# A change to a kernel

A Trainium2 kernel in Tile. Each change is traced through the code before it is run; then its result is given, and at the end why.

## The inputs

From the reference program:

~~~python
kernel_name = 'mk_perceiver_d2_seqx_r4_c8f04e'
~~~

The reference program's inputs, by name, type and shape:

~~~text
x: float32 [2, 256, 256]
ctx_1024: float32 [2, 4096, 256]
mask_1x1xSxS2_ik0: int32 [1, 1, 256, 4096]
L0_attn_W_DQ: float32 [256, 32]
L0_attn_b_DQ: float32 [32]
L0_attn_W_UQ: float32 [32, 1024]
L0_attn_b_UQ: float32 [1024]
L0_attn_W_DKV: float32 [256, 32]
L0_attn_b_DKV: float32 [32]
L0_attn_W_UK: float32 [32, 1024]
L0_attn_b_UK: float32 [1024]
L0_attn_W_UV: float32 [32, 1024]
L0_attn_b_UV: float32 [1024]
L0_attn_W_QR: float32 [32, 256]
L0_attn_b_QR: float32 [256]
L0_attn_W_KR: float32 [256, 32]
L0_attn_b_KR: float32 [32]
L0_attn_W_O: float32 [1024, 256]
L0_attn_b_O: float32 [256]
L0_ffn_gate_w: float32 [8, 256]
L0_ffn_we_gate: float32 [8, 256, 688]
L0_ffn_we_up: float32 [8, 256, 688]
L0_ffn_we_down: float32 [8, 688, 256]
L0_ffn_sw_gate: float32 [256, 688]
L0_ffn_sw_up: float32 [256, 688]
L0_ffn_sw_down: float32 [688, 256]
L1_xattn_w_out: float32 [256, 256]
L1_xattn_b_out: float32 [256]
L1_attn_Wq: float32 [256, 256]
L1_attn_bq: float32 [256]
L1_attn_Wk: float32 [256, 256]
L1_attn_bk: float32 [256]
L1_attn_Wv: float32 [256, 256]
L1_attn_bv: float32 [256]
L1_ffn_sim_matrix: float32 [256, 16]
L1_ffn_gates: float32 [16]
L1_ffn_q_proj: float32 [16, 256, 64]
L1_ffn_k_proj: float32 [16, 256, 64]
L1_ffn_v_proj: float32 [16, 256, 64]
L1_ffn_o_proj: float32 [16, 64, 256]
~~~

## The kernel

This version passes the check below. Parts that the changes do not touch are left out, as marked.

~~~python
import math
from contextlib import ExitStack
import concourse.bass as bass
import concourse.tile as tile
from concourse import mybir
from concourse.masks import make_identity
from concourse._compat import with_exitstack
F32 = mybir.dt.float32
BF16 = mybir.dt.bfloat16
I32 = mybir.dt.int32
AF = mybir.ActivationFunctionType
ALU = mybir.AluOpType
AX = mybir.AxisListType
PSUM = bass.MemoryType.PSUM
P = 128
B, S, D = 2, 256, 256
NT = 4
S2 = 4096
NKC = S2 // P
NEG = -1e20
@with_exitstack
def tile_perceiver(ctx: ExitStack, tc: tile.TileContext, t):
    nc = tc.nc
    def pool(es, name, bufs, space=None):
        kw = {} if space is None else {"space": space}
        return es.enter_context(tc.tile_pool(name=name, bufs=bufs, **kw))
    cst = pool(ctx, "cst", 1)
    until_xattn = ExitStack()
    big = pool(until_xattn, "big", 1)
    turn = [0]
    def evac(out, in_):
# ... lines 32 to 34 left out
        else:
            nc.scalar.copy(out, in_)
    def bcast(ap, n):
        return ap.unsqueeze(len(ap.shape)).to_broadcast(list(ap.shape) + [n])
    x = cst.tile([P, NT, D], F32, name="x")
    xn = cst.tile([P, NT, D], F32, name="xn")
    xnT = cst.tile([P, 2, NT * P], F32, name="xnT")
    nc.sync.dma_start(x, t["x"].rearrange("b (q p) d -> p (b q) d", p=P))
    V = big.tile([P, B * NKC, 16 * 17 + 16], F32, name="V")
    Vh = V[:, :, 0 : 16 * 17].rearrange("p n (h w) -> p n h w", w=17)
    nc.gpsimd.memset(V[:, :, 16 * 17 :], 0.0)
    for n in range(0, B * NKC, 32):
        nc.gpsimd.memset(Vh[:, n : n + 32, :, 16:17], 1.0)
    ident = cst.tile([P, P], F32, name="ident")
    make_identity(nc, ident)
    identb = cst.tile([P, P], BF16, name="identb")
    nc.vector.tensor_copy(identb, ident)
    eps = cst.tile([P, 1], F32, name="eps")
    nc.gpsimd.memset(eps, 1e-5)
    ones = cst.tile([P, P], F32, name="ones")
    nc.gpsimd.memset(ones, 1.0)
    upper = cst.tile([P, P], F32, name="upper")
    nc.gpsimd.affine_select(
        out=upper, in_=ones, compare_op=ALU.is_ge, fill=0.0, base=0,
        pattern=[[1, P]], channel_multiplier=-1,
    )
    falling = cst.tile([P, 16], F32, name="falling")
    nc.gpsimd.iota(falling, pattern=[[-1, 16]], base=16, channel_multiplier=0, allow_small_or_imprecise_dtypes=True)
    def layernorm_stats(mv, sm, tt):
        st = sm.tile([P, 6], F32, name="st", bufs=2)
        nc.vector.bn_stats(st, x[:, tt, :])
        nc.vector.bn_aggr(mv[:, tt, :], st)
    def layernorm_T(es, tag, scale_rows=None, mv=None):
        sm = pool(es, f"ln_{tag}", 1)
        pt = pool(es, f"lnp_{tag}", 2, PSUM)
        if mv is None:
            mv = sm.tile([P, NT, 2], F32, name="mv")
            for tt in range(NT):
                layernorm_stats(mv, sm, tt)
        rstd = sm.tile([P, NT], F32, name="rstd")
        nc.scalar.activation(rstd, mv[:, :, 1], AF.Sqrt, bias=eps)
        nc.vector.reciprocal(rstd, rstd)
        for tt in range(NT):
            nc.vector.tensor_scalar(
                xn[:, tt, :], x[:, tt, :], mv[:, tt, 0:1], rstd[:, tt : tt + 1],
                op0=ALU.subtract, op1=ALU.mult,
            )
            if scale_rows is not None:
                nc.vector.tensor_scalar_mul(xn[:, tt, :], xn[:, tt, :], scale_rows[:, tt % 2 : tt % 2 + 1])
        transpose_tokens(pt, xnT, xn)
    def transpose_tokens(pt, dst, src, name="ps_t"):
        for k in range(2):
            ps = pt.tile([P, NT * P], F32, name=name)
            for tt in range(NT):
                nc.tensor.transpose(
                    ps[:, tt * P : (tt + 1) * P], src[:, tt, k * P : (k + 1) * P], ident
                )
            evac(dst[:, k, :], ps)
# ... lines 93 to 99 stand in the diff
            nc.vector.reduce_max(top, v, axis=AX.X)
            nc.vector.tensor_tensor(s, v, bcast(top, n), ALU.is_equal)
            nc.vector.tensor_tensor(s, s, rank, ALU.mult)
            nc.vector.reduce_max(top, s, axis=AX.X)
# ... lines 104 to 116 stand in the diff
            nc.sync.dma_start(
                ct, t["ctxT"][e].rearrange("(k p) f -> p k f", p=P)[:, :, fb * FB : (fb + 1) * FB]
            )
            n0 = e * NKC + fb * (FB // P)
            cn = ctp.tile([P, FB // P, D], F32, name="cn")
            nc.sync.dma_start(
                cn,
                t["ctx"][e, fb * FB : (fb + 1) * FB, :].rearrange("(n p) d -> p n d", p=P),
            )
            for j in range(FB // P):
                nc.gpsimd.tensor_copy(Vh[:, n0 + j, :, 0:16], cn[:, j, :].rearrange("p (h w) -> p h w", w=16))
            return ct, cn
        cts = {(0, 0): load_ctx(0, 0)}
        with ExitStack() as es1:
            layernorm_T(es1, "a")
        pp = pool(es, "ph", 3, PSUM)
        pa = pool(es, "pacc", 2, PSUM)
# ... lines 134 to 137 left out
        for j, at, n in ((0, 0, "DQ"), (0, 64, "DQ"), (1, 0, "DKV"), (1, 64, "KR")):
            nc.gpsimd.dma_start(
                w1[:, j, :, at : at + 32], t[f"L0_attn_W_{n}"].rearrange("(k p) c -> p k c", p=P)
            )
            nc.gpsimd.dma_start(b1[at : at + 32, j : j + 1], t[f"L0_attn_b_{n}"].unsqueeze(1))
        nc.vector.memset(b1[32:33, :], 1.0)
        nc.vector.memset(b1[96:97, 0:1], 1.0)
        bDKV = wm.tile([P, 32], F32, name="bDKV")
        nc.gpsimd.dma_start(bDKV, t["L0_attn_b_DKV"].partition_broadcast(P))
        wO = wm.tile([P, 8, D], F32, name="wO")
        nc.gpsimd.dma_start(wO, t["L0_attn_W_O"].rearrange("(h p) c -> p h c", p=P))
        wup = wm.tile([33, 3, 1024], F32, name="wup")
        for j, n in enumerate(("UQ", "UK", "UV")):
            nc.gpsimd.dma_start(wup[0:32, j, :], t[f"L0_attn_W_{n}"])
            nc.gpsimd.dma_start(wup[32:33, j, :], t[f"L0_attn_b_{n}"].unsqueeze(0))
        wqr = wm.tile([33, 256], F32, name="wqr")
        nc.gpsimd.dma_start(wqr[0:32, :], t["L0_attn_W_QR"])
# ... lines 155 to 160 stand in the diff
        bO = wm.tile([P, D], F32, name="bO")
        nc.gpsimd.dma_start(bO, t["L0_attn_b_O"].partition_broadcast(P))
        def mla_weights(pp):
            for j in range(3):
                pw = pp.tile([P, 2, D], F32, name="ph")
                pv = pw.rearrange("p a b -> p (a b)").rearrange("p (h c) -> p h c", c=64)
                for h in range(8):
                    nc.tensor.transpose(pv[:, h, 0:33], wup[:, j, h * P : (h + 1) * P], ident[0:33, 0:33])
                evac(up[:, j, :, 0:33], pv[:, :, 0:33])
            pm = pp.tile([P, 2, D], F32, name="ph")
            pmv = pm.rearrange("p a b -> p (a b)").rearrange("p (h c) -> p h c", c=64)
            for h in range(8):
                nc.tensor.matmul(
                    pmv[0:33, h, :], lhsT=up[:, 1, h, 0:33], rhs=up[:, 0, h, :], start=True, stop=True
                )
            for h in range(8):
                nc.tensor.matmul(
                    pmv[64:96, h, 0:33], lhsT=wqr[:, h * 32 : (h + 1) * 32], rhs=ident[0:33, 0:33],
                    start=True, stop=True,
                )
            nc.vector.tensor_copy(M[0:33], pmv[0:33])
            nc.scalar.copy(M[64:96, :, 0:33], pmv[64:96, :, 0:33])
            pn = pp.tile([P, 2, D], F32, name="ph")
            for h in range(8):
                j = h % 4
                nc.tensor.matmul(
                    pn[32 * j : 32 * j + 32, h // 4, :], lhsT=up[:, 2, h, 0:32], rhs=wO[:, h, :],
                    start=True, stop=True,
                )
            nc.vector.tensor_copy(N4, pn)
            rows = ctp.tile([P, 2, FB], F32, name="ct")[:, 0, :].rearrange("p (h q) -> p h q", q=P)
            nc.scalar.copy(rows, bcast(up[:, 2, :, 32], P))
            pb = pp.tile([P, 2, D], F32, name="ph")
# ... lines 194 to 199 stand in the diff
            for j in range(2):
                for qb in range(2):
                    nc.tensor.matmul(
                        acc[e][qb],
                        lhsT=g[:, j, qb * P : (qb + 1) * P],
                        rhs=cn[:, fc % 8 + j, :],
                        start=(fc + j == 0),
                        stop=(fc + j == NKC - 1),
                    )
            if fc + 2 == NKC:
                for qb in range(2):
                    xs = x[:, e * 2 + qb, :]
                    nc.vector.tensor_add(xs, acc[e][qb], xs)
        waiting = None
        for e, fc in pairs:
            fb = fc // 8
            if fc % 8 == 0:
                nxt = (e, fb + 1) if fb + 1 < 4 else (e + 1, 0)
                if nxt[0] < B:
                    cts[nxt] = load_ctx(*nxt)
            if fc == 0:
                acc[e] = [pa.tile([P, D], F32, name=f"acc{qb}") for qb in range(2)]
            ct, cn = cts[(e, fb)]
            ph = pp.tile([P, 2, D], F32, name="ph")
            for j in range(2):
                for k in range(2):
                    f0 = (fc % 8 + j) * P
                    nc.tensor.matmul(
                        ph[:, j, :], lhsT=ct[:, k, f0 : f0 + P], rhs=xnT[:, k, e * D : (e + 1) * D],
                        start=(k == 0), stop=(k == 1),
                    )
            g = gp.tile([P, 2, D], F32, name="g")
            nc.scalar.activation(g, ph, AF.Gelu_apprx_tanh)
# ... lines 233 to 239 stand in the diff
            layernorm_T(es1, "b")
        wk = pool(es, "mla", 1)
        wk2 = pool(es, "mla2", 2)
        p_sc = pool(es, "mla_s", 4, PSUM)
        p_t = pool(es, "mla_t", 2, PSUM)
        p_u = pool(es, "mla_u", 1, PSUM)
        p_j = pool(es, "mla_j", 1, PSUM)
        scale = 1.0 / math.sqrt(128 + 32)
        cq = wk.tile([P, NT * P], F32, name="cq")
        ck_ = wk.tile([P, NT * P], F32, name="ck_")
        nc.gpsimd.memset(cq[96:128, :], 0.0)
        for j, (dst, m) in enumerate(((ck_, 96), (cq, 97))):
            jj = 1 - j
            pc = p_sc.tile([P, 512], F32, name="sc")
            for k in range(2):
                nc.tensor.matmul(
                    pc[0:m, :], lhsT=w1[:, jj, k, 0:m], rhs=xnT[:, k, :], start=(k == 0), stop=(k == 1)
                )
            nc.vector.tensor_scalar_add(dst[0:m, :], pc[0:m, :], b1[0:m, jj : jj + 1])
        ckv = wk.tile([P, NT, 32], F32, name="ckv")
        pk = p_j.tile([P, NT, 32], F32, name="pj")
        for tt in range(NT):
            for k in range(2):
                nc.tensor.matmul(
                    pk[:, tt, :], lhsT=xnT[:, k, tt * P : (tt + 1) * P], rhs=w1[:, 1, k, 0:32],
                    start=(k == 0), stop=(k == 1),
                )
        nc.vector.tensor_add(ckv, pk, bDKV.unsqueeze(1).to_broadcast([P, NT, 32]))
        G = wk.tile([P, 4, NT * P], F32, name="G")
        def keys_of(p):
            pg = p_sc.tile([P, 512], F32, name="sc")
            for j in range(2):
                nc.tensor.matmul(
                    pg[64 * j : 64 * j + 64, :], lhsT=M[:, 2 * p + j, :], rhs=ck_[0:96, :], start=True, stop=True
                )
            nc.scalar.copy(G[:, p, :], pg)
        def scores(b, p):
            scs = [p_sc.tile([P, 2, S], F32, name="sc") for _ in range(2)]
            for qb in range(2):
                for j in range(2):
                    q0 = b * S + qb * P
                    nc.tensor.matmul(
                        scs[j][:, qb, :], lhsT=cq[64 * j : 64 * j + 64, q0 : q0 + P],
                        rhs=G[64 * j : 64 * j + 64, p, b * S : (b + 1) * S], start=True, stop=True,
                    )
            prs = []
            for j in range(2):
                sc = scs[j]
                mx = wk2.tile([P, 2], F32, name="mx")
                nc.vector.reduce_max(mx, sc, axis=AX.X)
                nc.vector.tensor_scalar_mul(mx, mx, -scale)
                pr = wk2.tile([P, 2, S], F32, name="pr", bufs=4)
                den = wk2.tile([P, 2], F32, name="den")
                for qb in range(2):
                    nc.scalar.activation(
                        pr[:, qb, :], sc[:, qb, :], AF.Exp, bias=mx[:, qb : qb + 1], scale=scale,
                        accum_out=den[:, qb : qb + 1],
                    )
                nc.vector.reciprocal(den, den)
                nc.vector.tensor_tensor(pr, pr, bcast(den, S), ALU.mult)
# ... lines 300 to 302 left out
        uT = wk.tile([P, B, 2, S], F32, name="uT")
        def values(b, p, prs):
            grp = p // 2
            if p % 2 == 0:
                pus[b, grp] = p_u.tile([P, S], F32, name="pu")
            pu = pus[b, grp]
            prTs = []
            for j in range(2):
                pT = p_t.tile([P, 2, S], F32, name="pT")
                for kb in range(2):
                    for qb in range(2):
                        nc.tensor.transpose(
                            pT[:, kb, qb * P : (qb + 1) * P], prs[j][:, qb, kb * P : (kb + 1) * P], ident
                        )
                prT = wk2.tile([P, 2, S], F32, name="prT", bufs=4)
                nc.scalar.copy(prT, pT)
                prTs.append(prT)
            for kb in range(2):
                for j in range(2):
                    r = 32 * ((p % 2) * 2 + j)
                    nc.tensor.matmul(
                        pu[r : r + 32, :], lhsT=ckv[:, 2 * b + kb, :], rhs=prTs[j][:, kb, :],
                        start=(kb == 0), stop=(kb == 1),
                    )
            if p % 2:
                nc.vector.tensor_copy(uT[:, b, grp, :], pu)
        def project_out(b):
            for qb in range(2):
                tt = b * 2 + qb
                px = p_j.tile([P, D], F32, name="pj")
                for grp in range(2):
                    nc.tensor.matmul(
                        px, lhsT=uT[:, b, grp, qb * P : (qb + 1) * P], rhs=N4[:, grp, :],
                        start=(grp == 0), stop=(grp == 1),
                    )
                nc.vector.tensor_add(x[:, tt, :], px, x[:, tt, :])
        for tt in range(NT):
            nc.vector.tensor_add(x[:, tt, :], x[:, tt, :], bO)
        keys_of(0)
        held = None
        for b in range(B):
            for p in range(4):
                prs = scores(b, p)
                if b == 0 and p + 1 < 4:
                    keys_of(p + 1)
                if held:
                    values(*held)
                    if held[1] == 3:
                        project_out(held[0])
                held = (b, p, prs)
# ... lines 353 to 379 stand in the diff
            nc.sync.dma_start(wg, srcs[0].rearrange("(k p) f -> p k f", p=P))
            nc.sync.dma_start(wu, srcs[1].rearrange("(k p) f -> p k f", p=P))
# ... lines 382 to 398 stand in the diff
                    pl[:, tt, :], lhsT=xnT[:, k, tt * P : (tt + 1) * P], rhs=gw[:, k, :],
                    start=(k == 0), stop=(k == 1),
                )
        prob = sm.tile([P, NT, 8], F32, name="prob")
        red = sm.tile([P, NT], F32, name="red")
        nc.vector.reduce_max(red, pl, axis=AX.X)
        nc.vector.tensor_tensor(prob, pl, bcast(red, 8), ALU.subtract)
        nc.scalar.activation(prob, prob, AF.Exp)
# ... lines 407 to 503 stand in the diff
    bq = wh.tile([P, 3, 2], F32, name="bq")
    dft = wh.tile([P, 2, D], F32, name="dft")
    gates = wh.tile([P, 16], F32, name="gates")
    with ExitStack() as es:
        sm = pool(es, "xa", 2)
        wk = pool(es, "xa1", 1)
        UNITS = [(b, h) for b in range(B) for h in range(16)]
        KEYS = 5
        kbuf = []
        for i in range(KEYS):
            kt_ = wk.tile([P, 1024], F32, name=f"keys{i}")
            nc.gpsimd.memset(kt_, 1.0)
# ... lines 516 to 527 left out
        wo = wk.tile([P, 2, D], F32, name="wo")
        nc.sync.dma_start(wo, t["w_outT"].rearrange("(k p) c -> p k c", p=P))
        bo = wk.tile([P, D], F32, name="bo")
        nc.gpsimd.dma_start(bo, t["L1_xattn_b_out"].partition_broadcast(P))
        stack = wk.tile([P, 32], F32, name="stack")
        for g in range(4):
            nc.vector.tensor_copy(stack[32 * g : 32 * g + 32, :], ident[32 * g : 32 * g + 32, 32 * g : 32 * g + 32])
        q0 = wk.tile([P, 4, S], F32, name="q0")
        nc.gpsimd.memset(q0, 0.0)
        npad = []
        for i in range(2):
            n_ = wk.tile([P, 2, 4, 32], F32, name=f"npad{i}")
            nc.gpsimd.memset(n_, 0.0)
            npad.append(n_)
        with ExitStack() as es1:
            layernorm_T(es1, "d", scale_rows=anyq)
        def load_queries(u, queues):
# ... lines 545 to 548 left out
            for g in range(4):
                queues[g % len(queues)].dma_start(
                    q0[32 * g : 32 * g + 16, u % 4, :], xnT[p0 : p0 + 16, h // 8, b * S : (b + 1) * S]
# ... lines 552 to 554 left out
        for j, n in enumerate("qkv"):
            nc.sync.dma_start(wq[:, j], t[f"W{n}T"].rearrange("(k p) e -> p k e", p=P))
            with nc.allow_non_contiguous_dma(reason="biases by channel"):
# ... lines 558 to 560 left out
        p_s = pool(es, "xa_s", 2, PSUM)
        p_e = pool(es, "xa_e", 3, PSUM)
        p_a = pool(es, "xa_a", 1, PSUM)
        pa = p_a.tile([P, S], F32, name="pav")
        ao = wk.tile([P, NT, D], F32, name="ao")
        LEAD = 12
        mxs, q1s = {}, {}
        def max_mms(i):
            u, s = divmod(i, 8)
            b, h = UNITS[u]
            qb, c, gp = s // 4, (s // 2) % 2, s % 2
            if s == 0:
                load_keys(u + 2)
                load_queries(u + 2, (nc.sync,))
                mxs[u] = sm.tile([P, 2, 4], F32, name="mx", bufs=3)
            pm = p_s.tile([P, 2, 512], F32, name="pm")
            for j in range(2):
                g = 2 * gp + j
                nc.tensor.matmul(
                    pm[:, j, :], lhsT=q0[32 * g : 32 * g + 32, u % 4, qb * P : (qb + 1) * P],
# ... lines 581 to 583 left out
            view = maskN[:, qb, :].rearrange("p (g c k) -> p g c k", g=4, c=2)[:, 2 * gp : 2 * gp + 2, c, :]
# ... lines 585 to 592 left out
        def queries(u):
            b, h = UNITS[u]
            pt = p_e.tile([P, 512], F32, name="pe")[:, 0:S]
# ... lines 596 to 606 left out
        def combine(u, av):
            b, h = UNITS[u]
            pt = p_e.tile([P, 512], F32, name="pe")
# ... lines 610 to 619 left out
        held = []
# ... lines 621 to 623 left out
        for T in range(-LEAD, n_steps + 4):
            i = T + LEAD
            tiles = []
            if 0 <= T < n_steps:
# ... lines 628 to 630 left out
                for g in gs:
                    pe = p_e.tile([P, 512], F32, name="pe")
                    kt = g * 8 + 2 * tp
# ... lines 634 to 692 left out
        for n0 in (0, 8):
# ... lines 694 to 705 left out
        for tt in range(NT):
# ... lines 707 to 741 left out
    with ExitStack() as es:
        wk = pool(es, "ha", 1)
# ... lines 744 to 760 left out
        ps = pool(es, "ha_p", 6, PSUM)
        ps2 = pool(es, "ha_c", 2, PSUM)
# ... lines 763 to 823 left out
        def running_sum(b):
            pc = ps2.tile([P, 2, D], F32, name="pc")
# ... lines 826 to 829 left out
        def back(b, pc, qn):
# ... lines 831 to 835 left out
            pt = ps.tile([P, 2, S], F32, name="pf")
# ... lines 837 to 840 left out
            nc.scalar.copy(zT, pt)
            po = ps.tile([P, 2, D], F32, name="pf")
# ... lines 843 to 850 left out
            for tt in (2 * b, 2 * b + 1):
                layernorm_stats(mvf, wk, tt)
# ... lines 853 to 867 left out
        pg = ps.tile([P, 2, D], F32, name="pf")
        for k in range(2):
            nc.tensor.matmul(pg[:, 0, 0:16], lhsT=ones, rhs=sims[:, k, :], start=(k == 0), stop=(k == 1))
        rs = wl.tile([P, 16], F32, name="rs")
        nc.scalar.activation(rs, pg[:, 0, 0:16], AF.Sqrt)
# ... lines 873 to 875 left out
        nc.vector.tensor_mul(sims, sim, rs.unsqueeze(1).to_broadcast([P, 2, 16]))
    with ExitStack() as es:
        with ExitStack() as es1:
            layernorm_T(es1, "f", mv=mvf)
        wk = pool(es, "me", 1)
        wk2 = pool(es, "me2", 2)
        pb = pool(es, "me_p", 2, PSUM)
        pa = pool(es, "me_a", 4, PSUM)
        E = 16
        sq = wk2.tile([P, D], F32, name="sq2")
        rn = wk.tile([P, NT], F32, name="rn")
        for tt in range(NT):
            nc.scalar.activation(sq, xn[:, tt, :], AF.Square, accum_out=rn[:, tt : tt + 1])
        nc.scalar.activation(rn, rn, AF.Sqrt)
        early = wk.tile([P, 1], F32, name="early")
# ... lines 891 to 893 left out
        select = wk.tile([E, E, 64], F32, name="select")
        nc.gpsimd.tensor_copy(select, bcast(ident[0:E, 0:E], 64))
        selectf = select.rearrange("e f d -> e (f d)")
        causal = wk.tile([P, 2, S], F32, name="causal")
        nc.gpsimd.memset(causal, 0.0)
        nc.gpsimd.affine_select(
            out=causal, in_=causal, compare_op=ALU.is_ge, fill=-1e30, base=0,
            pattern=[[P, 2], [-1, S]], channel_multiplier=1,
        )
        pg = pa.tile([P, 2, S], F32, name="pa")
        for tt in range(NT):
            for k in range(2):
                nc.tensor.matmul(
                    pg[:, 0, tt * E : (tt + 1) * E], lhsT=xnT[:, k, tt * P : (tt + 1) * P], rhs=sims[:, k, :],
                    start=(k == 0), stop=(k == 1),
                )
        lg = wk.tile([P, NT, E], F32, name="lg")
        nc.vector.tensor_tensor(
            lg, pg[:, 0, 0 : NT * E].rearrange("p (t e) -> p t e", e=E), bcast(rn, E), ALU.mult
        )
        nc.vector.tensor_tensor(lg, lg, sig.unsqueeze(1).to_broadcast([P, NT, E]), ALU.subtract)
        rw = wk.tile([P, NT, E], F32, name="rw")
        nc.vector.tensor_scalar_max(rw, lg, 0.0)
        red = wk.tile([P, NT], F32, name="red2")
# ... lines 918 to 924 stand in the diff
        nc.vector.reduce_max(none, mask, axis=AX.X)
        nc.vector.tensor_scalar(none, none, -1.0, 1.0, op0=ALU.mult, op1=ALU.add)
        nc.vector.tensor_mul(sel, sel, bcast(none, E))
        nc.vector.tensor_add(mask, mask, sel)
        nc.vector.tensor_mul(rw, rw, mask)
        nc.vector.reduce_sum(red, rw, axis=AX.X)
        nc.vector.reciprocal(red, red)
        nc.vector.tensor_mul(rw, rw, bcast(red, E))
        qkv = wk.tile([P, NT, 4, 64], F32, name="qkv")
        def project(tt, j):
            pp = pb.tile([P, 1024], F32, name="pp")
            for hf in range(2):
                for k in range(2):
                    nc.tensor.matmul(
                        pp[:, hf * 512 : (hf + 1) * 512], lhsT=xnT[:, k, tt * P : (tt + 1) * P],
                        rhs=proj[:, j, k, hf * 512 : (hf + 1) * 512], start=(k == 0), stop=(k == 1),
                    )
            pw = wk2.tile([P, 1024], F32, name="pw", bufs=3)
            nc.vector.tensor_tensor(
                pw.rearrange("p (e d) -> p e d", d=64), pp.rearrange("p (e d) -> p e d", d=64),
                bcast(rw[:, tt, :], 64), ALU.mult,
            )
            if (tt, j) == (NT - 1, 2):
                nc.vector.reduce_sum(qkv[:, tt, j, :], pw.rearrange("p (e d) -> p d e", d=64), axis=AX.X)
                nc.scalar.copy(qkv[:, tt, 3, :], qkv[:, tt, 2, :])
                return
            for n in (512, 256, 128):
                nc.gpsimd.tensor_tensor(pw[:, 0:n], pw[:, 0:n], pw[:, n : 2 * n], ALU.add)
            for d in (j, 3) if j == 2 else (j,):
                nc.gpsimd.tensor_tensor(qkv[:, tt, d, :], pw[:, 0:64], pw[:, 64:128], ALU.add)
        def attention(b):
            tts = (2 * b, 2 * b + 1)
            pt = pa.tile([P, 2, S], F32, name="pa")
            for j in range(2):
                for n, tt in enumerate(tts):
                    nc.tensor.transpose(pt[0:64, j, n * P : (n + 1) * P], qkv[:, tt, j, :], ident)
            qkT = wk2.tile([64, 2, S], F32, name="qkT")
            nc.scalar.copy(qkT, pt[0:64])
# ... lines 963 to 970 left out
            for n in range(2):
                nc.vector.tensor_tensor_reduce(
                    out=sc[:, n, :], in0=psc[:, n, :], in1=causal[:, n, :], scale=1.0, scalar=-3.0e38,
                    op0=ALU.add, op1=ALU.max, accum_out=mx[:, n : n + 1],
# ... lines 975 to 984 left out
            nc.vector.tensor_tensor(pr, pr, bcast(den, S), ALU.mult)
            pt = pa.tile([P, 2, S], F32, name="pa")
            for n, tt in enumerate(tts):
                nc.tensor.transpose(pt[0:E, 0, n * P : (n + 1) * P], rw[:, tt, :], ident)
            rwT = wk2.tile([E, S], F32, name="rwT")
            nc.scalar.copy(rwT, pt[0:E, 0, :])
            R = wk2.tile([P, 8, S], F32, name="R")
            for h in range(2):
                pR = pb.tile([P, 1024], F32, name="pp")
# ... lines 994 to 999 left out
                nc.scalar.copy(R[:, 4 * h : 4 * h + 4, :].rearrange("p n q -> p (n q)"), pR)
            yield
            pt = pa.tile([P, 2, S], F32, name="pa")
# ... lines 1003 to 1013 left out
            at = wk2.tile([P, S], F32, name="at")
# ... lines 1015 to 1029 left out
        for tt in range(2):
# ... lines 1031 to 1033 left out
        for tt in range(2, NT):
# ... lines 1035 to 1039 left out
        for _ in attention(1):
# ... lines 1041 to 1083 left out
~~~

## The check

Each version is built for the chip and then run in the instruction-level simulator with its race detector on. The run must end, and the outputs must be finite and agree with the reference within bounds. A version can fail by a data race, a semaphore race, a deadlock, NaN or inf, wrong values, a read of memory that it has not written, or a refusal by the build. The simulator fills memory that was never written with NaN and refuses most reads of bytes that still belong to an earlier tile. Tile gives a tile its slot at its first write; tiles of one tag take their slots in the order in which the code first writes them, while other ready work may be reordered; a deadlock over slots is found when the kernel is built.

## Change 1, to the kernel above

~~~diff
--- before.py
+++ after.py
@@ -93,7 +93,8 @@
     def chosen_two(sm, vals, n, tag, far):
         rank = falling[:, 0:n].unsqueeze(1).to_broadcast([P, NT, n])
         top = sm.tile([P, NT], F32, name=f"top{tag}")
-        sel = [sm.tile([P, NT, n], F32, name=f"sel{tag}{i}") for i in range(2)]
+        both = sm.tile([P, 2, NT, n], F32, name=f"sel{tag}")
+        sel = [both[:, i] for i in range(2)]
         rest = sm.tile([P, NT, n], F32, name=f"rest{tag}")
         for i, v in enumerate((vals, rest)):
             s = sel[i]
@@ -104,13 +105,28 @@
             nc.vector.tensor_tensor(s, s, bcast(top, n), ALU.is_equal)
             if i == 0:
                 nc.vector.scalar_tensor_tensor(rest, s, -far, vals, op0=ALU.mult, op1=ALU.add)
-        nc.vector.tensor_add(sel[0], sel[0], sel[1])
-        return sel[0]
+        return both
+    maskN = big.tile([P, 2, S2], BF16, name="maskN")
+    maskA = big.tile([P, 4, S], BF16, name="maskA")
+    maskM = big.tile([P, 28, S], I32, name="maskM")
+    anyq = big.tile([P, 2], F32, name="anyq")
+    anyb = big.tile([P, S], BF16, name="anyb")
+    def step_tiles(s):
+        return (2 - 2 * (s % 2), 3 - 2 * (s % 2)), s // 2
+    added_tiles = sorted(step_tiles(s)[0][1] * 8 + 2 * step_tiles(s)[1] for s in (1, 5))
+    by_vector = [step_tiles(s)[0][0] * 8 + 2 * step_tiles(s)[1] for s in (0, 3, 6)]
+    ADDED = {kt: 2 * n for n, kt in enumerate(added_tiles)}
+    KEPT = {kt: 2 * n for n, kt in enumerate(k for k in range(0, NKC, 2) if k not in ADDED)}
+    TILES, ALWAYS = 15, 9
+    dr = pool(ctx, "dram", 1, bass.MemoryType.DRAM)
+    xnd = dr.tile([NT * P, D], F32, name="xnd")
+    eod = dr.tile([TILES * P, D], F32, name="eod")
     mla = ExitStack()
     wm = pool(mla, "mla_w", 1)
     with ExitStack() as es:
         ctp = pool(es, "ctp", 2)
         gp = pool(es, "gp", 3)
+        mp = pool(es, "mask_i", 1)
         FB = 1024
         def load_ctx(e, fb):
             ct = ctp.tile([P, 2, FB], F32, name="ct")
@@ -155,6 +171,10 @@
         nc.gpsimd.dma_start(wqr[32:33, :], t["L0_attn_b_QR"].unsqueeze(0))
         up = wm.tile([P, 3, 8, 64], F32, name="up")
         nc.vector.memset(up, 0.0)
+        nc.scalar.dma_start(
+            eod[ALWAYS * P :, :].rearrange("(n p) d -> p n d", p=P),
+            up.rearrange("p a h c -> p (a h c)").rearrange("p (n d) -> p n d", d=D),
+        )
         M = wm.tile([96, 8, 64], F32, name="M")
         nc.vector.memset(M, 0.0)
         N4 = wm.tile([P, 2, D], F32, name="N4")
@@ -194,6 +214,41 @@
             for h in range(8):
                 nc.tensor.matmul(pb[:, 0, :], lhsT=rows[:, h, :], rhs=wO[:, h, :], start=(h == 0), stop=(h == 7))
             nc.vector.tensor_add(bO, pb[:, 0, :], bO)
+        anyp = mp.tile([P, 2, 8], F32, name="anyp")
+        def mask_part(i, pp):
+            if i < 16:
+                qb, c = i // 8, i % 8
+                mi = mp.tile([P, 512], I32, name="mi")
+                nc.sync.dma_start(mi, t["mask"][0, 0, qb * P : (qb + 1) * P, c * 512 : (c + 1) * 512])
+                dst = maskN[:, qb, c * 512 : (c + 1) * 512]
+                nc.vector.tensor_scalar(dst, mi, 0.0, NEG, op0=ALU.is_equal, op1=ALU.mult)
+                nc.vector.reduce_max(anyp[:, qb, c : c + 1], dst, axis=AX.X)
+            elif i == 16:
+                nc.vector.reduce_max(anyq, anyp, axis=AX.X)
+                nc.vector.tensor_scalar(anyq, anyq, NEG / 2, None, op0=ALU.is_gt)
+                rows = mp.tile([P, 2, P], F32, name="anyrows")
+                nc.vector.tensor_copy(rows, bcast(anyq, P))
+                pq = pp.tile([P, 2, D], F32, name="ph")
+                for qb in range(2):
+                    nc.tensor.matmul(
+                        pq[:, 0, qb * P : (qb + 1) * P], lhsT=rows[:, qb, :], rhs=ident, start=True, stop=True
+                    )
+                    nc.vector.tensor_scalar_mul(maskN[:, qb, :], maskN[:, qb, :], anyq[:, qb : qb + 1])
+                nc.vector.tensor_copy(anyb, pq[:, 0, :])
+            else:
+                kt = 2 * (i - 17)
+                mi = mp.tile([P, 512], I32, name="mi")
+                v = mi.rearrange("p (n q) -> p n q", q=S)
+                nc.sync.dma_start(v, t["maskT"][kt * P : (kt + 2) * P, :].rearrange("(n p) q -> p n q", p=P))
+                rows = anyb.unsqueeze(1).to_broadcast([P, 2, S])
+                if kt in ADDED:
+                    dst = maskA[:, ADDED[kt] : ADDED[kt] + 2, :]
+                    nc.vector.scalar_tensor_tensor(dst, v, 0.0, rows, op0=ALU.is_equal, op1=ALU.mult)
+                    nc.vector.tensor_scalar(dst, dst, NEG, None, op0=ALU.mult)
+                else:
+                    dst = maskM[:, KEPT[kt] : KEPT[kt] + 2, :]
+                    nc.vector.scalar_tensor_tensor(dst, v, 0.0, rows, op0=ALU.is_equal, op1=ALU.mult)
+                    nc.vector.tensor_scalar(dst, dst, -1.0, 1.0, op0=ALU.mult, op1=ALU.add)
         pairs = [(e, fc) for e in range(B) for fc in range(0, NKC, 2)]
         acc = {}
         def second(e, fc, g, cn):
@@ -233,7 +288,9 @@
             if waiting:
                 second(*waiting)
             waiting = (e, fc, g, cn)
+            mask_part(e * 16 + fc // 2, pp)
         second(*waiting)
+        mask_part(32, pp)
         mla_weights(pp)
     with ExitStack() as es:
         with ExitStack() as es1:
@@ -353,27 +410,18 @@
         values(*held)
         project_out(1)
     mla.close()
-    maskN = big.tile([P, 2, S2], BF16, name="maskN")
-    maskA = big.tile([P, 4, S], BF16, name="maskA")
-    maskM = big.tile([P, 28, S], I32, name="maskM")
-    anyq = big.tile([P, 2], F32, name="anyq")
-    anyb = big.tile([P, S], BF16, name="anyb")
-    def step_tiles(s):
-        return (2 - 2 * (s % 2), 3 - 2 * (s % 2)), s // 2
-    added_tiles = sorted(step_tiles(s)[0][1] * 8 + 2 * step_tiles(s)[1] for s in (1, 5))
-    by_vector = [step_tiles(s)[0][0] * 8 + 2 * step_tiles(s)[1] for s in (0, 3, 6)]
-    ADDED = {kt: 2 * n for n, kt in enumerate(added_tiles)}
-    KEPT = {kt: 2 * n for n, kt in enumerate(k for k in range(0, NKC, 2) if k not in ADDED)}
     with ExitStack() as es:
         wp = pool(es, "moe_w", 2)
         DF = 688
         NC6 = 6
         size = [P] * 5 + [DF - 5 * P]
         def load_expert(e):
-            if e < 8:
-                srcs = [t[f"L0_ffn_we_{n}"][e] for n in ("gate", "up", "down")]
+            if e is None:
+                srcs = [t[f"L0_ffn_sw_{n}"] for n in ("gate", "up", "down")]
             else:
-                srcs = [t[f"L0_ffn_sw_{n}"] for n in ("gate", "up", "down")]
+                srcs = [
+                    t[f"L0_ffn_we_{n}"][bass.ds(e, 1)].rearrange("e a b -> (e a) b") for n in ("gate", "up", "down")
+                ]
             wg = wp.tile([P, 2, DF], F32, name="wg")
             wu = wp.tile([P, 2, DF], F32, name="wu")
             wd = wp.tile([P, NC6, D], F32, name="wd")
@@ -382,17 +430,83 @@
             nc.sync.dma_start(wd[:, 0:5, :], srcs[2][0 : 5 * P, :].rearrange("(c p) h -> p c h", p=P))
             nc.sync.dma_start(wd[0 : size[5], 5, :], srcs[2][5 * P : DF, :])
             return wg, wu, wd
-        experts = [8, 0, 1, 2, 3, 4, 5, 6, 7]
-        loaded = {e: load_expert(e) for e in experts[:2]}
+        shared = load_expert(None)
         with ExitStack() as es1:
             layernorm_T(es1, "c")
+        nc.sync.dma_start(xnd.rearrange("(n p) d -> p n d", p=P), xn)
         sm = pool(es, "moe_s", 1)
         hp = pool(es, "moe_h", 2)
-        ps = pool(es, "moe_p", 2, PSUM)
+        ps = pool(es, "moe_p", 1, PSUM)
+        ps2 = pool(es, "moe_q", 2, PSUM)
+        steps = sm.tile([P, 4], F32, name="steps")
+        nc.gpsimd.iota(steps, pattern=[[P, 4]], base=0, channel_multiplier=0, allow_small_or_imprecise_dtypes=True)
+        place = sm.tile([P, P], F32, name="place")
+        nc.gpsimd.iota(place, pattern=[[1, P]], base=1, channel_multiplier=0, allow_small_or_imprecise_dtypes=True)
+        tiles = sm.tile([P, TILES], F32, name="tiles")
+        nc.gpsimd.iota(tiles, pattern=[[1, TILES]], base=0, channel_multiplier=0, allow_small_or_imprecise_dtypes=True)
+        token = sm.tile([P, NT], F32, name="token")
+        nc.gpsimd.iota(token, pattern=[[P, NT]], base=0, channel_multiplier=1, allow_small_or_imprecise_dtypes=True)
+        upto = sm.tile([P, 8, 8], F32, name="upto")
+        nc.gpsimd.affine_select(
+            out=upto, in_=ones[:, 0:64].rearrange("p (a b) -> p a b", b=8), compare_op=ALU.is_ge, fill=0.0,
+            base=0, pattern=[[1, 8], [-1, 8]], channel_multiplier=0,
+        )
         gw = sm.tile([P, 2, 8], F32, name="gw")
         with nc.allow_non_contiguous_dma(reason="small"):
             nc.gpsimd.dma_start(gw, t["gate_wT"].rearrange("(k p) e -> p k e", p=P))
-        pl = ps.tile([P, NT, 8], F32, name="pl", bufs=1)
+        def token_tile(tt):
+            return [xnT[:, k, tt * P : (tt + 1) * P] for k in range(2)]
+        def up(xT, w):
+            wg, wu, _ = w
+            ga = ps.tile([P, 512], F32, name="ga")
+            gb = ps.tile([P, 512], F32, name="gb")
+            ua = ps.tile([P, 512], F32, name="ua")
+            for out, m, f0, n in ((ga, wg, 0, 512), (gb[:, 0:176], wg, 512, 176), (gb[:, 256:432], wu, 512, 176), (ua, wu, 0, 512)):
+                for k in range(2):
+                    nc.tensor.matmul(out[:, 0:n], lhsT=xT[k], rhs=m[:, k, f0 : f0 + n], start=(k == 0), stop=(k == 1))
+            h = hp.tile([P, DF], F32, name="h")
+            nc.scalar.activation(h[:, 0:512], ga, AF.Silu)
+            nc.scalar.activation(h[:, 512:DF], gb[:, 0:176], AF.Silu)
+            nc.vector.tensor_mul(h[:, 512:DF], gb[:, 256:432], h[:, 512:DF])
+            nc.vector.tensor_mul(h[:, 0:512], ua, h[:, 0:512])
+            return h
+        def turned(h):
+            pT = ps.tile([P, 8, P], F32, name="pT")
+            for c in range(NC6):
+                m = size[c]
+                nc.tensor.transpose(pT[0:m, c, :], h[:, c * P : c * P + m], ident)
+            hT = hp.tile([P, NC6, P], F32, name="hT")
+            nc.scalar.copy(hT[:, 0:4, :], pT[:, 0:4, :])
+            nc.vector.tensor_copy(hT[:, 4, :], pT[:, 4, :])
+            nc.vector.tensor_copy(hT[0 : size[5], 5, :], pT[0 : size[5], 5, :])
+            return hT
+        def down(hT, w):
+            py = ps.tile([P, D], F32, name="py")
+            for c in range(NC6):
+                m = size[c]
+                nc.tensor.matmul(py, lhsT=hT[0:m, c, :], rhs=w[2][0:m, c, :], start=(c == 0), stop=(c == NC6 - 1))
+            return py
+        def gathered(j):
+            xg = hp.tile([P, D], F32, name="xg")
+            nc.gpsimd.indirect_dma_start(
+                out=xg, out_offset=None, in_=xnd,
+                in_offset=bass.IndirectOffsetOnAxis(ap=slot_token[:, j : j + 1], axis=0),
+            )
+            return xg
+        def slot_tile(xg):
+            px = ps2.tile([P, D], F32, name="px")
+            for k in range(2):
+                nc.tensor.transpose(px[:, k * P : (k + 1) * P], xg[:, k * P : (k + 1) * P], ident)
+            xT = hp.tile([P, 2, P], F32, name="xT")
+            nc.vector.tensor_copy(xT, px.rearrange("p (k q) -> p k q", k=2))
+            return [xT[:, k, :] for k in range(2)]
+        def keep(j, py):
+            eo = hp.tile([P, D], F32, name="eo")
+            nc.scalar.copy(eo, py)
+            nc.scalar.dma_start(eod[j * P : (j + 1) * P, :], eo)
+        def add_shared(tt, py):
+            nc.vector.tensor_add(x[:, tt, :], py, x[:, tt, :])
+        pl = ps2.tile([P, D], F32, name="px")[:, 0 : NT * 8].rearrange("p (n e) -> p n e", e=8)
         for tt in range(NT):
             for k in range(2):
                 nc.tensor.matmul(
@@ -407,97 +521,150 @@
         nc.vector.reduce_sum(red, prob, axis=AX.X)
         nc.vector.reciprocal(red, red)
         nc.vector.tensor_mul(prob, prob, bcast(red, 8))
-        cw = chosen_two(sm, prob, 8, "moe", 4.0)
-        nc.vector.tensor_mul(cw, cw, prob)
-        nc.vector.reduce_sum(red, cw, axis=AX.X)
+        two = chosen_two(sm, prob, 8, "moe", 4.0)
+        chosen = sm.tile([P, NT, 8], F32, name="chosen")
+        nc.vector.tensor_add(chosen, two[:, 0], two[:, 1])
+        h = up(token_tile(0), shared)
+        pc = ps2.tile([P, D], F32, name="px")[:, 0:64].rearrange("p (a n e) -> p a n e", a=2, e=8)
+        flat = chosen.rearrange("p n e -> p (n e)")
+        nc.tensor.matmul(pc[:, 0].rearrange("p n e -> p (n e)"), lhsT=ones, rhs=flat, start=True, stop=True)
+        nc.tensor.matmul(pc[:, 1].rearrange("p n e -> p (n e)"), lhsT=upper, rhs=flat, start=True, stop=True)
+        before = sm.tile([P, NT + 1, 8], F32, name="before")
+        nc.vector.memset(before[:, 0, :], 0.0)
+        for tt in range(NT):
+            nc.vector.tensor_add(before[:, tt + 1, :], pc[:, 0, tt, :], before[:, tt, :])
+        more = sm.tile([P, 8, 4], F32, name="more")
+        nc.vector.tensor_tensor(
+            more, bcast(before[:, NT, :], 4), steps.unsqueeze(1).to_broadcast([P, 8, 4]), ALU.is_gt
+        )
+        count = sm.tile([P, 8], F32, name="count")
+        nc.vector.reduce_sum(count, more, axis=AX.X)
+        sums = sm.tile([P, 8, 8], F32, name="sums")
+        nc.vector.tensor_tensor(sums, upto, count.unsqueeze(1).to_broadcast([P, 8, 8]), ALU.mult)
+        end = sm.tile([P, 8], F32, name="end")
+        nc.vector.reduce_sum(end, sums, axis=AX.X)
+        past = sm.tile([1, TILES, 8], F32, name="past")
+        nc.vector.tensor_tensor(
+            past, end[0:1].unsqueeze(1).to_broadcast([1, TILES, 8]), bcast(tiles[0:1, :], 8), ALU.is_le
+        )
+        which = sm.tile([1, TILES + 1], F32, name="which")
+        nc.vector.reduce_sum(which[:, 0:TILES], past, axis=AX.X)
+        nc.vector.tensor_scalar_min(which[:, 0:TILES], which[:, 0:TILES], 7.0)
+        nc.vector.tensor_copy(which[:, TILES : TILES + 1], end[0:1, 7:8])
+        whichi = sm.tile([1, TILES + 1], I32, name="whichi")
+        nc.vector.tensor_copy(whichi, which)
+        rank = sm.tile([P, NT, 8], F32, name="rank")
+        nc.vector.tensor_add(rank, pc[:, 1], before[:, 0:NT, :])
+        part = sm.tile([P, 2, NT, 8], F32, name="part")
+        nc.vector.tensor_tensor(part, two, rank.unsqueeze(1).to_broadcast([P, 2, NT, 8]), ALU.mult)
+        rk = sm.tile([P, 2, NT], F32, name="rk")
+        nc.vector.reduce_sum(rk, part, axis=AX.X)
+        nc.vector.tensor_sub(end, end, count)
+        nc.vector.tensor_tensor(
+            part, two, end.unsqueeze(1).unsqueeze(1).to_broadcast([P, 2, NT, 8]), ALU.mult
+        )
+        tl = sm.tile([P, 2, NT], F32, name="tl")
+        nc.vector.reduce_sum(tl, part, axis=AX.X)
+        over = sm.tile([P, 2, NT, 3], F32, name="over")
+        nc.vector.tensor_tensor(
+            over, bcast(rk, 3), steps[:, 1:4].unsqueeze(1).unsqueeze(1).to_broadcast([P, 2, NT, 3]), ALU.is_gt
+        )
+        dv = sm.tile([P, 2, NT], F32, name="dv")
+        nc.vector.reduce_sum(dv, over, axis=AX.X)
+        nc.vector.tensor_add(tl, tl, dv)
+        nc.vector.scalar_tensor_tensor(rk, dv, -float(P), rk, op0=ALU.mult, op1=ALU.add)
+        inplace = sm.tile([P, 2, NT, P], F32, name="inplace")
+        intile = sm.tile([P, 2, NT, TILES], F32, name="intile")
+        nc.vector.tensor_tensor(
+            intile, bcast(tl, TILES), tiles.unsqueeze(1).unsqueeze(1).to_broadcast([P, 2, NT, TILES]), ALU.is_equal
+        )
+        nc.vector.tensor_tensor(
+            intile, intile, bcast(token.unsqueeze(1).to_broadcast([P, 2, NT]), TILES), ALU.mult
+        )
+        nc.vector.tensor_tensor(
+            inplace, bcast(rk, P), place.unsqueeze(1).unsqueeze(1).to_broadcast([P, 2, NT, P]), ALU.is_equal
+        )
+        pt = ps2.tile([P, D], F32, name="px")[:, 0:TILES]
+        for i in range(2):
+            for tt in range(NT):
+                nc.tensor.matmul(
+                    pt, lhsT=inplace[:, i, tt, :], rhs=intile[:, i, tt, :],
+                    start=(i + tt == 0), stop=(i + tt == NT),
+                )
+        slot_token = sm.tile([P, TILES], I32, name="slot_token")
+        nc.vector.tensor_copy(slot_token, pt)
+        nc.vector.scalar_tensor_tensor(tl, tl, float(P), rk, op0=ALU.mult, op1=ALU.add)
+        slot = sm.tile([P, 2, NT], I32, name="slot")
+        nc.vector.tensor_scalar_add(slot, tl, -1.0)
+        nc.vector.tensor_tensor(part, two, prob.unsqueeze(1).to_broadcast([P, 2, NT, 8]), ALU.mult)
+        cw = sm.tile([P, 2, NT], F32, name="cw")
+        nc.vector.reduce_sum(cw, part, axis=AX.X)
+        nc.vector.tensor_add(red, cw[:, 0], cw[:, 1])
         nc.vector.tensor_scalar_add(red, red, 1e-20)
         nc.vector.reciprocal(red, red)
-        nc.vector.tensor_mul(cw, cw, bcast(red, 8))
-        mp = pool(es, "mask_i", 1)
-        m_in = t["mask"][0, 0]
-        mT_in = t["maskT"]
-        def mask_part(i):
-            if i < 4:
-                qb, hf = i // 2, i % 2
-                mi = mp.tile([P, 2048], I32, name="mi")
-                nc.gpsimd.dma_start(mi, m_in[qb * P : (qb + 1) * P, hf * 2048 : (hf + 1) * 2048])
-                dst = maskN[:, qb, hf * 2048 : (hf + 1) * 2048]
-                nc.vector.tensor_scalar(dst, mi, 0.0, NEG, op0=ALU.is_equal, op1=ALU.mult)
-            elif i == 4:
-                nc.vector.reduce_max(anyq, maskN, axis=AX.X)
-                nc.vector.tensor_scalar(anyq, anyq, NEG / 2, None, op0=ALU.is_gt)
-                rows = sm.tile([P, 2, P], F32, name="anyrows")
-                nc.vector.tensor_copy(rows, bcast(anyq, P))
-                pq = ps.tile([P, S], F32, name="pl", bufs=1)
-                for qb in range(2):
-                    nc.tensor.matmul(
-                        pq[:, qb * P : (qb + 1) * P], lhsT=rows[:, qb, :], rhs=ident, start=True, stop=True
-                    )
-                    nc.vector.tensor_scalar_mul(maskN[:, qb, :], maskN[:, qb, :], anyq[:, qb : qb + 1])
-                nc.vector.tensor_copy(anyb, pq)
+        nc.vector.tensor_mul(cw, cw, red.unsqueeze(1).to_broadcast([P, 2, NT]))
+        def expert_of(j):
+            return nc.values_load(
+                whichi[0:1, j : j + 1], engines=[mybir.EngineType.SP], min_val=0, max_val=7,
+                skip_runtime_bounds_check_because="a sum of eight comparisons, at most seven by the minimum",
+            )
+        work = [("s", 0), ("s", 1)] + [("e", j) for j in range(ALWAYS)] + [("s", 2), ("s", 3)]
+        weights = {("s", 0): shared, ("s", 1): shared}
+        rows = {j: gathered(j) for j in range(2)}
+        weights["e", 0] = load_expert(expert_of(0))
+        xTs = {("s", tt): token_tile(tt) for tt in range(NT)}
+        def results(u, py):
+            if u[0] == "s":
+                add_shared(u[1], py)
             else:
-                n0 = (i - 5) * 8
-                mi = mp.tile([P, 2048], I32, name="mi")
-                nc.gpsimd.dma_start(
-                    mi.rearrange("p (n q) -> p n q", q=S),
-                    mT_in[n0 * P : (n0 + 8) * P, :].rearrange("(n p) q -> p n q", p=P),
-                )
-                view = mi.rearrange("p (n q) -> p n q", q=S)
-                rows = anyb.unsqueeze(1).to_broadcast([P, 2, S])
-                for k2 in range(0, 8, 2):
-                    v, kt = view[:, k2 : k2 + 2, :], n0 + k2
-                    if kt in ADDED:
-                        dst = maskA[:, ADDED[kt] : ADDED[kt] + 2, :]
-                        nc.vector.scalar_tensor_tensor(dst, v, 0.0, rows, op0=ALU.is_equal, op1=ALU.mult)
-                        nc.vector.tensor_scalar(dst, dst, NEG, None, op0=ALU.mult)
-                    else:
-                        dst = maskM[:, KEPT[kt] : KEPT[kt] + 2, :]
-                        nc.vector.scalar_tensor_tensor(dst, v, 0.0, rows, op0=ALU.is_equal, op1=ALU.mult)
-                        nc.vector.tensor_scalar(dst, dst, -1.0, 1.0, op0=ALU.mult, op1=ALU.add)
-        def up(e):
-            wg, wu, wd = loaded[e]
-            hT = hp.tile([P, NC6, NT * P], F32, name="hT")
-            for c in range(NC6):
-                m = size[c]
-                pg = ps.tile([P, 512], F32, name="pg")
-                pu = ps.tile([P, 512], F32, name="pu")
-                for w, pd in ((wg, pg), (wu, pu)):
-                    for k in range(2):
-                        nc.tensor.matmul(
-                            pd[0:m, :], lhsT=w[:, k, c * P : c * P + m], rhs=xnT[:, k, :],
-                            start=(k == 0), stop=(k == 1),
+                keep(u[1], py)
+        def rest(j):
+            with tc.If(n_tiles > j):
+                w = load_expert(expert_of(j))
+                xT = slot_tile(gathered(j))
+                hT = turned(up(xT, w))
+                keep(j, down(hT, w))
+                if j + 1 < TILES:
+                    rest(j + 1)
+        G = {}
+        for n, u in enumerate(work):
+            nxt = work[n + 1] if n + 1 < len(work) else None
+            hT = turned(h)
+            if n + 2 < len(work) and work[n + 2][0] == "e":
+                xTs[work[n + 2]] = slot_tile(rows[work[n + 2][1]])
+            if nxt and u != ("e", ALWAYS - 1):
+                h = up(xTs[nxt], weights[nxt])
+            py = down(hT, weights[u])
+            results(u, py)
+            if u == ("s", 1):
+                weights["e", 1] = load_expert(expert_of(1))
+            elif u[0] == "e":
+                j = u[1]
+                if j + 2 < ALWAYS:
+                    weights["e", j + 2] = load_expert(expert_of(j + 2))
+            if n + 3 < len(work) and work[n + 3][0] == "e" and work[n + 3][1] >= 2:
+                rows[work[n + 3][1]] = gathered(work[n + 3][1])
+            if u == ("e", 4):
+                n_tiles = nc.values_load(
+                    whichi[0:1, TILES : TILES + 1], min_val=8, max_val=TILES,
+                    skip_runtime_bounds_check_because="the experts' tiles, of 1024 pairs",
+                )
+            if u == ("e", ALWAYS - 1):
+                rest(ALWAYS)
+                weights["s", 2] = weights["s", 3] = load_expert(None)
+                h = up(xTs["s", 2], weights["s", 2])
+                for tt in range(NT):
+                    for i in range(2):
+                        G[tt, i] = hp.tile([P, D], F32, name="G", bufs=8)
+                        nc.gpsimd.indirect_dma_start(
+                            out=G[tt, i], out_offset=None, in_=eod,
+                            in_offset=bass.IndirectOffsetOnAxis(ap=slot[:, i, tt : tt + 1], axis=0),
                         )
-                sg = hp.tile([P, 512], F32, name="sg")
-                nc.scalar.activation(sg[0:m, :], pg[0:m, :], AF.Silu)
-                nc.vector.tensor_mul(hT[0:m, c, :], pu[0:m, :], sg[0:m, :])
-            return hT
-        def down(e, hT):
-            wd = loaded[e][2]
-            for tt in range(NT):
-                py = ps.tile([P, D], F32, name="py")
-                for c in range(NC6):
-                    m = size[c]
-                    nc.tensor.matmul(
-                        py, lhsT=hT[0:m, c, tt * P : (tt + 1) * P], rhs=wd[0:m, c, :],
-                        start=(c == 0), stop=(c == NC6 - 1),
-                    )
-                xs = x[:, tt, :]
-                if e == 8:
-                    nc.vector.tensor_add(xs, py, xs)
-                else:
-                    nc.vector.scalar_tensor_tensor(
-                        xs, py, cw[:, tt, e : e + 1], xs, op0=ALU.mult, op1=ALU.add
-                    )
-        held = None
-        for i, e in enumerate(experts):
-            hT = up(e)
-            if held is not None:
-                down(*held)
-                if i + 1 < len(experts):
-                    loaded[experts[i + 1]] = load_expert(experts[i + 1])
-            mask_part(i)
-            held = (e, hT)
-        down(*held)
+        for tt in range(NT):
+            for i in range(2):
+                nc.vector.scalar_tensor_tensor(
+                    x[:, tt, :], G[tt, i], cw[:, i, tt : tt + 1], x[:, tt, :], op0=ALU.mult, op1=ALU.add
+                )
     last = ExitStack()
     wh = last.enter_context(tc.tile_pool(name="ha_w", bufs=1, side="right"))
     wq = wh.tile([P, 3, 2, D], F32, name="wq")
@@ -918,7 +1085,9 @@
         nc.vector.reduce_max(red, rw, axis=AX.X)
         nc.vector.tensor_tensor(rw, rw, bcast(red, E), ALU.subtract)
         nc.scalar.activation(rw, rw, AF.Exp)
-        sel = chosen_two(wk, lg, E, "me", 1e4)
+        two = chosen_two(wk, lg, E, "me", 1e4)
+        sel = two[:, 0]
+        nc.vector.tensor_add(sel, two[:, 0], two[:, 1])
         mask = wk.tile([P, NT, E], F32, name="mask")
         nc.vector.tensor_scalar(mask, lg, 0.0, None, op0=ALU.is_gt)
         none = wk.tile([P, NT], F32, name="none")
~~~

### Trace

1. Hunks, in order.
- `chosen_two`: one tile `both` [P,2,NT,n] replaces two `sel` tiles, and is returned unsummed.
- The mask tiles move from after `mla.close()` to before `wm`, still in `big`. DRAM tiles `xnd` [512,256] and `eod` [1920,256] are new, and pool `mask_i` moves into the first phase.
- `up` zeros go to `eod` rows 1152..1919 on the scalar queue.
- `mask_part` moves into the first phase: 33 calls, tag `mi` [P,512], one `ph` use.
- MoE: dense experts become routed tiles, with `values_load`, `indirect_dma_start` and nested `tc.If`. PSUM tags are `ga gb ua pT py` and `px`.
- The later router sums `two` itself.

2. `chosen_two`. `sel = [both[:, i] for i in range(2)]` gives [P,4,n] views, written by the same ops as before. The last hunk does `nc.vector.tensor_add(sel, two[:, 0], two[:, 1])`, which is the removed sum. Closed.

3. Does the first phase still fit in SBUF? Bytes per partition:
- `cst`: 3×4096 + 512 + 256 + 32 + 512 + 512 + 64 = 14176.
- `big`: V 64×288×4 = 73728; maskN 16384; maskA 2048; maskM 28672; anyq 32; anyb 512. Total 121376.
- `wm`: wO 8192, wup 12288, wqr 1024, up 6144, M 2048, N4 2048, bO 1024, bDKV 128, b1 32, and w1 (its line is left out) at most about 2048 if 128 wide. Total 34976.
- `ctp` 2×16384 = 32768; `gp` 6144; `mask_i` 64 + 2048 + 1024 = 3136; `ln_a` about 128.

The sum is 212704. The Trainium skill's SBUF page gives 224 KiB less 16 KiB of scratch, about 208 KiB, taken here as about 212,800. It fits with about 100 bytes to spare, or more if w1 is 97 wide. Small hidden constants could matter; nothing printed shows them.

4. MoE space: 14176 + 121376 + `wp` 2×17152 = 169856. `moe_s` is about 8.4 KB (inplace 4096, the rest small). `moe_h` is 2×(2752+3072+1024+1024+1024) + 8×1024 = 25984. The sum is near 204.3 KB, which fits. PSUM: ga, gb, ua, py take one bank each, pT (4096 B) takes two, and px has two buffers: 8 of 8. First phase: ph 3 and acc 2×2 = 7.

5. `mask_part` indices. `e * 16 + fc // 2` runs 0..31, then 32 is called after the loop. i = 0..15 covers qb 0..1, c 0..7, so all of maskN and anyp is written before i = 16 reads it. i = 17..32 gives kt = 0..30, so 16 pairs: 14 to maskM (28 tiles) and 2 to maskA (4 tiles). `v` is [P,2,256] over 512 columns, which matches. anyb is written at 16 and first read at 17. The single `mi` slot is released by vector ops that wait on nothing later. `pq` takes a `ph` slot; its two `start=True` matmuls write disjoint columns and accumulate nothing, so cleared bits do no harm.

6. Name capture. `def up`, `G` and `rest` rebind outer names that `mla_weights` and `keys_of` close over. Both have run by then; `chosen_two`'s `rest` and `rank` are locals. Closed.

7. Routing arithmetic. There are 1024 pairs. `more` compares an expert's total with 0, 128, 256, 384, giving ceil(n/128) up to 4. The sum of tiles lies in 8..15, matching `min_val=8, max_val=TILES`. `upto` keeps a−b ≥ 0, so `end` is an inclusive cumulative sum. `past` counts experts with end ≤ tile, capped at 7. `which` copies `end` before `tensor_sub(end, end, count)`, in code order. `upper` keeps q ≥ p, so its matmul gives an inclusive rank from 1; with `before` it is global. `over` counts steps strictly below rk, so rk 128 stays in tile 0 and 129 becomes place 1 of tile 1. `place` starts at base 1. Slot = 128·tl + rk − 1, maximum 1919, inside `eod`.

8. Is the `pt` group closed correctly? `start=(i + tt == 0)` holds only at (0,0); `stop=(i + tt == NT)` needs 4, met only at (1,3), the last. Empty places sum to token 0, a valid row. `slot_token` is written in full before `gathered(0)`.

9. Pipeline by hand. Work is s0, s1, e0..e8, s2, s3.
- n=0: `slot_tile(rows[0])`, up(s1), down(s0).
- n=1: slot_tile for 1, up(e0) with weights loaded ahead, down(s1), then load e1 into the slot of `shared`, whose last reader is that down; gather 2 into row 0's slot, already transposed.
- n=2: xT for e2 reuses e0's buffer, read by up(e0) at n=1; up(e1); down(e0); load e2.
- n=10 (e8): no up beforehand; down, keep, then `rest(9)` loads into e7's slot, released at n=9. After it comes `load_expert(None)`, then up(s2).
- n=11: up(s3) with the same weights; n=12: nothing next.

No slot waits on a later instruction in code order. ga, gb and ua have one buffer, read by activations and multiplies that need only matmuls already issued. `h` and `hT` have two.

10. gb: the gate group finishes before the up group starts in the same bank, so the second `first_mm` interrupts no open sum. ScalarE reads 0:176 and VectorE reads 256:432; the multiply also needs that activation's output, so the PSUM page's collision rule is satisfied by order.

11. `turned`: c = 5 has m = 48, and pT[0:48], hT[0:48], wd[0:48] are all limited alike, so unwritten partitions go unread. c = 0..3 lie in one bank and 4..5 in the other; ScalarE and VectorE copy different banks.

12. DRAM. `xnd` is stored on sync, then gathered by GpSimd; `eod` gets zeros, up to 15 `keep` stores, then eight gathers. Same-queue order would not suffice by the DMA page, but these are pool tiles whose accesses are tracked, including those inside the If. Rows 0..1151 are always written by e0..e8, and the rest hold zeros or a result: nothing unwritten.

13. Dynamic weights: the register is loaded on SP and used by `nc.sync.dma_start` on SP. `n_tiles` is loaded with no engine list before the If. Indirect DMAs issue from GpSimd, as the DMA page requires. GpSimd touches no PSUM in the new code. Vector ops have at most one PSUM tensor input: `pc[:, 1]` with `before`, `py` with `x`.

14. Weighting: `cw` = chosen probabilities normalised by their sum, applied to G per (i, tt). The same sum as the dense form.

15. Forecast: no certain fault is met. The riskiest places are the SBUF total with some 100 bytes left, closed by the sum in step 3, and the gather of `eod` after conditional stores, closed by its being a tracked pool tile. A pass is the likely result, with refusal over space the main alternative.

Verdict before the run: it passes the check (chance of passing: 73 in 100).

### Result

The version passed the check. It also gave the right result on a Trainium2 chip.

## Why change 1 passed

A near version deadlocked:

~~~text
DeadlockException: Deadlock detected!
Tile wg_2109 (needed by I-2105, BassTileConditionalBlock from kernel.py::618) is waiting for a slot of tag 'wg' (without tag= or offset=, a tile's tag is its name) of pool 'moe_w' (bufs=2); only 1 of that tag's slots is held (by wg_2061), but this control-flow block can't start until as many are free as its body uses.
If the tiles on a line above must be live at the same time, raise bufs= for their tag or give some of them another tag.
  line 1245, in kernel: with tile.TileContext(nc) as tc:
~~~

From that version to this one (the hunks that bear on the fault; 4 others are left out):

~~~diff
--- before.py
+++ after.py
@@ -629,5 +633,5 @@
             if n + 2 < len(work) and work[n + 2][0] == "e":
                 xTs[work[n + 2]] = slot_tile(rows[work[n + 2][1]])
-            if nxt:
+            if nxt and u != ("e", ALWAYS - 1):
                 h = up(xTs[nxt], weights[nxt])
             py = down(hT, weights[u])
@@ -639,6 +643,4 @@
                 if j + 2 < ALWAYS:
                     weights["e", j + 2] = load_expert(expert_of(j + 2))
-                elif j + 2 == ALWAYS:
-                    weights["s", 2] = weights["s", 3] = load_expert(None)
             if n + 3 < len(work) and work[n + 3][0] == "e" and work[n + 3][1] >= 2:
                 rows[work[n + 3][1]] = gathered(work[n + 3][1])
@@ -650,4 +652,6 @@
             if u == ("e", ALWAYS - 1):
                 rest(ALWAYS)
+                weights["s", 2] = weights["s", 3] = load_expert(None)
+                h = up(xTs["s", 2], weights["s", 2])
                 for tt in range(NT):
                     for i in range(2):
~~~

The easiest place to break was the slots of `wg` (`moe_w`, bufs=2) at `rest(ALWAYS)`, whose nested `tc.If` bodies load the weights for tiles 9 to 14 (`load_expert(expert_of(j))`). The message gives the rule: a control-flow block cannot start until as many slots of a tag are free as its body uses.

The near version loaded the shared weights at `elif j + 2 == ALWAYS`, after e7's `down`. It also ran `up` of `("s", 2)` before `rest`. The shared `wg` (likely wg_2061) then still had a reader behind the block, `up` of `("s", 3)`, so it held its slot while the block waited for it: a cycle. The message says only one slot was held, so one free slot did not suffice.

Here `load_expert(None)` stands after `rest(ALWAYS)`, and `if nxt and u != ("e", ALWAYS - 1)` skips the early `up`. At the block, `wg` of e7 and e8 have had their last reader: `up(e8)` runs at n=9, before e7's `down`; e8's `wd` is read by the `down` before `rest`. Both slots can therefore be free, and the shared load comes afterwards. The near build gave no program; this version passed the check and was right on the chip.

The trace in hindsight. Step 9 decided it: it traced n=10 as "no up beforehand; down, keep, then `rest(9)`", with `load_expert(None)` after it. It is incomplete rather than false: it frees only e7's slot, while by the message the block waits for as many slots as its body uses; e8's are free too.

Step 15 put the risk on SBUF space and the `eod` gather, not on the block. Step 4's "about 8.4 KB" for `moe_s` recounts to 8160 bytes; the fit stands. The sums of step 3 (212704, about 100 spare) recount. Step 6 is wrong about `rest`: `mla_weights` and `keys_of` close over `up` and `G` but not `rest`; its conclusion stands. Step 3 assumed `w1` from left-out lines, and step 12's tracking of stores inside the If rested on a guess; the pass fits both.

To carry over. When a change places a Tile conditional block that allocates from a pool, check for each tag that no tile read after the block still holds a slot its body needs; a later-used tile loaded before the block can deadlock the build.
